# A change to a kernel

A Trainium2 kernel in raw Bass. Each change is traced through the code before it is run; then its result is given, and at the end why.

## The inputs

The reference program's inputs, by name, type and shape:

~~~text
x: float32 [8, 100, 2048]
ctx_4096: float32 [8, 722, 2048]
g_xattn: float32 [1]
g_ffn: float32 [1]
L0_ffn_qweight: int32 [2048, 1536]
L0_ffn_weight_scale: float32 [2048, 1]
L0_ffn_weight_zero_point: float32 [2048, 1]
L0_ffn_bias: float32 [2048]
~~~

## The kernel

This version passes the check below. Parts that the changes do not touch are left out, as marked.

~~~python
from contextlib import ExitStack
import concourse.bass as bass
from concourse import mybir
F32 = mybir.dt.float32
F32R = mybir.dt.float32r
F16 = mybir.dt.float16
I32 = mybir.dt.int32
U16 = mybir.dt.uint16
ALU = mybir.AluOpType
ACT = mybir.ActivationFunctionType
AX = mybir.AxisListType
EPS = 1e-5
X_SCALE = 256.0
BIAS16 = 1024 + 32
def flamingo_block(nc, x, ctx_in, g_xattn, g_ffn, qweight, wscale, wzero, wbias, out):
    B, R, D = x.shape
    K = ctx_in.shape[1]
    N, WP = qweight.shape
    P = 128
    CH = D // P
    GW = K // 2
    assert K % 2 == 0 and GW <= 512 and R <= P
    ROWS = [P, P, GW - 2 * P] * 2
    FIRST = [0, P, 2 * P, GW, GW + P, GW + 2 * P]
    NT = len(ROWS)
    NCH = D // 512
    G4 = D // 4
    LAST = B - 1
    RING = 5
    HALVED = 5
    PAIRS = 3
    ORDER = [0, 1, 2, 5, 3, 4]
    LAST_ORDER = [0, 1, 5, 3, 2, 4]
    AHEAD = 3
    MW = GW + GW % 2
    NB = N // 512
    MT = -(-B * R // P)
    MROWS = [min(P, B * R - m * P) for m in range(MT)]
    RT = 4
    EARLY = (LAST * R) // P
    TAIL = MROWS[-1]
    STRIPS = P // 32
    assert TAIL <= 32 and CH % STRIPS == 0 and EARLY == MT - 2
    with ExitStack() as stack:
        def sb(name, shape, dt=F32):
            return stack.enter_context(nc.sbuf_tensor(name, shape, dt))
        def psum(name, shape):
            return stack.enter_context(nc.psum_tensor(name, shape, F32))
        def sem(name):
            return stack.enter_context(nc.semaphore(name))
        x1_dram = nc.dram_tensor("x1_scratch", (B, R, D), F32, kind="Internal").ap()
        rows_dram = nc.dram_tensor("rows_scratch", (B * R, D), F32, kind="Internal").ap()
        rs_dram = nc.dram_tensor("rs_scratch", (B * R, 1), F32, kind="Internal").ap()
        x1_rows = x1_dram.rearrange("b r d -> (b r) d")
        out_rows = out.rearrange("b r n -> (b r) n")
        raw = sb("raw", [P, 2, NT, D])
        xT_tail = sb("xT_tail", [P, 2, CH, 32], F16)
        with ExitStack() as attention:
            qT = attention.enter_context(nc.sbuf_tensor("qT", [P, 2, CH, R], F32R))
            khi, klo = (attention.enter_context(nc.sbuf_tensor(name, [P, RING, MW], F32R)) for name in ("khi", "klo"))
        consts = sb("consts", [P, 3, D])
        sb("consts_rest", [P, 736])
        assert 3 * D + 736 >= 2 * CH * R + 2 * RING * MW + 32
        xa = sb("xa", [P, D])
        xres = [sb(f"xres{k}", [P, D]) for k in range(2)]
        E = sb("E", [P, 2, GW])
        ph = sb("ph", [P, 2, HALVED, R], F32R)
        pT = sb("pT", [P, R])
        ident = sb("ident", [P, P])
        ident16 = sb("ident16", [P, P], F16)
        fold = sb("fold", [P, 32])
        fold_r = sb("fold_r", [P, 32], F32R)
        stats = sb("stats", [P, 2, NCH, 6])
        mr = sb("mr", [P, 2, 2])
        ln = sb("ln", [P, 2, 4])
        half = sb("half", [P, 1])
        soft = sb("soft", [P, 2, 4])
        shift = sb("shift", [P, 2])
        rsum = sb("rsum", [P, 2])
        rneg = sb("rneg", [P, 2])
        rs_all = sb("rs_all", [P, MT])
        gates = sb("gates", [P, 2])
        scale = sb("scale", [P, 2])
        tg = sb("tg", [P, 3])
        with ExitStack() as attention:
            vhi, vlo = (attention.enter_context(nc.sbuf_tensor(name, [P, PAIRS, D], F32R)) for name in ("vhi", "vlo"))
        with ExitStack() as ahead:
            parts_hi, parts_lo = (ahead.enter_context(nc.sbuf_tensor(name, [P, 512], F32R)) for name in ("parts_hi", "parts_lo"))
        late = sb("late", [P, 2 * PAIRS, D])
        def region(par, t, n=1):
            return raw[:, par, t:t + n, :].rearrange("p t d -> p (t d)")
        wraw = [region(0, 2 * k)[:, 0:WP].bitcast(I32) for k in range(2)]
        unp = [region(0, 1)[:, k * 1024:(k + 1) * 1024].bitcast(U16).rearrange("p (j g) -> p j g", j=4) for k in range(2)]
        WT = [region(0, 4, 2).bitcast(F16).rearrange("p (c n) -> p c n", c=CH),
              region(1, 3, 2).bitcast(F16).rearrange("p (c n) -> p c n", c=CH)]
        wn = [xa[:, k * 1024:(k + 1) * 1024].bitcast(F16) for k in range(2)]
        scB, bB, cB = (consts[:, k, :] for k in range(3))
        xrow = [xa[:, :], region(1, 2), late[:, 2, :]]
        XROW = [(0, 0), (0, 1), (1, 0), (0, 2), (2, 0), (1, 1), (0, 3)]
        xT = [b.bitcast(F16).rearrange("p (h c r) -> p h c r", h=2, c=CH)
              for b in (region(0, 3), region(1, 0), region(1, 1), late[:, 4, :], region(1, 5), xres[LAST % 2][:, :])] + [xT_tail]
        x1t = [late[:, 3, k * 512:(k + 1) * 512] for k in range(4)]
        ot = [late[:, 5, k * 512:(k + 1) * 512] for k in range(4)]
        S = psum("S", [P, 2, 512])
        S0 = psum("S0", [P, 2, 512])
        pv = [psum(f"pv{n}", [P, 512]) for n in range(2)] + [S0[:, n, :] for n in range(2)]
        T = [psum(f"T{k}", [P, 512]) for k in range(2)] + pv[0:2]
        ACC = [S[:, 0, :], S[:, 1, :]] + [b[:, :] for b in pv[0:2]] + pv[2:]
        NA = len(ACC)
        s_raw = [[sem(f"s_raw{p}{t}") for t in range(NT)] for p in range(2)]
        s_first = [[[sem(f"s_first{b}{g}{c}") for c in range(NCH)] for g in range(2)] for b in range(2)]
        s_xa0 = [sem(f"s_xa0{c}") for c in range(NCH)]
        s_xa = sem("s_xa")
        s_xres = [sem(f"s_xres{k}") for k in range(2)]
        s_gate = sem("s_gate")
        s_x1out = [sem(f"s_x1out{k}") for k in range(2)]
        s_rsout = sem("s_rsout")
        s_rsin = [sem(f"s_rsin{k}") for k in range(2)]
        s_w = [sem(f"s_w{k}") for k in range(2)]
        s_rowsout = sem("s_rowsout")
        s_xrow = [sem(f"s_xrow{k}") for k in range(3)]
        s_scB, s_bB, s_cB = sem("s_scB"), sem("s_bB"), sem("s_cB")
        s_x1t = [sem(f"s_x1t{k}") for k in range(4)]
        s_out = [sem(f"s_out{k}") for k in range(4)]
        s_id0 = sem("s_id0")
        s_id = sem("s_id")
        s_half = sem("s_half")
# ... lines 128 to 148 left out
        s_q = sem("s_q")
        s_shift = sem("s_shift")
        s_phi = sem("s_phi")
        s_vhi = sem("s_vhi")
        s_vlo = sem("s_vlo")
        s_vused = sem("s_vused")
        s_rows = sem("s_rows")
        s_rs = sem("s_rs")
# ... lines 157 to 175 left out
        FILL = {}
        fills = [0] * len(T)
        def fill(kind, i, n, first=0):
            for f in range(first, first + n):
                k = f % 4 if kind == "S" or kind == "q" and i < 2 else f % 2
                FILL[kind, i, f] = k, fills[k]
                fills[k] += 1
# ... lines 183 to 207 left out
        fill("W", RT + 3, 2)
        def bank(kind, i, f):
            return FILL[kind, i, f]
        def w_tiles_after(nb, m):
            if m == 4 and nb + 2 < NB:
                return [(nb + 2) * RT]
            if m < RT - 1 and 1 <= nb < NB - 1:
                return [(nb + 1) * RT + m + 1]
            return []
        def tile(j):
            nb, p = divmod(j, MT)
            return nb, p if nb < NB - 1 or p < MT - 2 else 2 * MT - 3 - p
        def batches_for(m):
            return -(-min(B * R, (m + 1) * P) // R)
        def halved(b):
            return HALVED if b < LAST else PAIRS
        def lo_made(eng, b, t):
            eng.wait_ge(s_vlo, b * HALVED + t + 1)
        def x1_stored(eng, n):
            for k in range(2):
                eng.wait_ge(s_x1out[k], 16 * len(range(k, n, 2)))
        block = stack.enter_context(nc.Block())
        @block.sync
        def _(sp):
            def load_ctx(b, t):
                sp.dma_start(raw[0:ROWS[t], b % 2, t, :], ctx_in[b, FIRST[t]:FIRST[t] + ROWS[t], :]).then_inc(s_raw[b % 2][t], 16)
            def used(b, t):
                if t < halved(b):
                    lo_made(sp, b, t)
                    if b == 0:
                        sp.wait_ge(s_scores, 1)
                else:
                    sp.wait_ge(s_pvt, b + 1)
            def next_x(b):
                k, u = bank("q", b - 1, 3)
                sp.wait_ge(s_turned[k], u + 1)
                sp.dma_start(xa[0:R, :], x[b]).then_inc(s_xa, 16)
            def next_xres(i):
                if i >= 2:
                    sp.wait_ge(s_rowsout, 16 * (i - 1))
                sp.dma_start(xres[i % 2][0:R, :], x[i]).then_inc(s_xres[i % 2], 16)
            def x1_out(i):
                sp.wait_ge(s_x1, i * NCH + NCH)
                sp.dma_start(x1_dram[i], xres[i % 2][0:R, :]).then_inc(s_x1out[i % 2], 16)
            def rows_out(i):
                sp.wait_ge(s_rows, i + 1)
                src = xres[i % 2 if i < LAST else 1 - i % 2]
                sp.dma_start(rows_dram[i * R:(i + 1) * R, :], src[0:R, :]).then_inc(s_rowsout, 16)
            def piece(c):
                return slice(c * 512, (c + 1) * 512)
            for c in (0, 2):
                sp.dma_start(xa[0:R, piece(c)], x[0, :, piece(c)]).then_inc(s_xa0[c], 16)
            def context_pieces(b):
                for g in range(2):
                    for c in range(NCH):
                        for t in range(3 * g, 3 * g + 3):
                            sp.dma_start(raw[0:ROWS[t], b, t, piece(c)],
                                         ctx_in[b, FIRST[t]:FIRST[t] + ROWS[t], piece(c)]).then_inc(s_first[b][g][c], 16)
            context_pieces(0)
            next_x(1)
# ... lines 268 to 286 left out
            def load_w(n):
                if n >= 2:
                    sp.wait_ge(s_u, n - 1)
                sp.dma_start(wraw[n % 2], qweight[n * P:(n + 1) * P, :]).then_inc(s_w[n % 2], 16)
            def load_rows(m):
                if m == 0:
                    k, u = bank("q", LAST, 3)
                    sp.wait_ge(s_turned[k], u + 1)
                elif m == 4:
                    sp.wait_ge(s_pv, B * NCH)
                elif XROW[m][1]:
                    k, u = bank("x", XROW.index((XROW[m][0], XROW[m][1] - 1)), 3)
                    sp.wait_ge(s_turned[k], u + 1)
                sp.wait_ge(s_rowsout, 16 * batches_for(m))
                k, u = XROW[m]
                sp.dma_start(xrow[k][0:MROWS[m], :], rows_dram[m * P:m * P + MROWS[m], :]).then_inc(s_xrow[k], 16)
            def load_x1(j):
                nb, m = tile(j)
                r = MROWS[m]
                if j == 0:
                    x1_stored(sp, LAST)
                if nb == 0 and m == EARLY:
                    x1_stored(sp, B)
                if j >= 4:
                    sp.wait_ge(s_o, j - 3)
                sp.dma_start(x1t[j % 4][0:r, :], x1_rows[m * P:m * P + r, nb * 512:(nb + 1) * 512]).then_inc(s_x1t[j % 4], 16)
# ... lines 313 to 332 left out
            load_w(RT)
            rows_out(LAST - 1)
            load_rows(3)
            load_w(RT + 1)
            load_rows(4)
            load_w(RT + 2)
            x1_out(LAST)
            for j in range(2):
                load_x1(j)
            sp.wait_ge(s_rsout, 16 * LAST)
            sp.dma_start(rs_all[:, 0:EARLY], rs_dram[0:EARLY * P, :].rearrange("(m p) o -> p (m o)", p=P),
                         allow_slow_non_contiguous=True).then_inc(s_rsin[0], 16)
            rows_out(LAST)
            for j in range(2, 4):
                load_x1(j)
            load_w(RT + 3)
            load_rows(5)
            load_rows(6)
            sp.wait_ge(s_rsout, 16 * B)
            for k in range(EARLY, MT):
                sp.dma_start(rs_all[0:MROWS[k], k:k + 1], rs_dram[k * P:k * P + MROWS[k], :],
                             allow_slow_non_contiguous=True).then_inc(s_rsin[1], 16)
            for j in range(NB * MT - 1):
                    nb, m = tile(j)
                    r = MROWS[m]
                    sp.wait_ge(s_o, j + 1)
                    sp.dma_start(out_rows[m * P:m * P + r, nb * 512:(nb + 1) * 512], ot[j % 4][0:r, :]).then_inc(s_out[j % 4], 16)
                    if j + 4 < NB * MT:
                        load_x1(j + 4)
                    if nb == 0 and m in (1, 3):
                        load_w(2 * RT + m // 2)
                    for n in w_tiles_after(nb, m):
# ... lines 365 to 368 left out
            for h in range(2):
                sp.wait_ge(s_o, j + 1 + h)
                sp.dma_start(out_rows[m * P:m * P + MROWS[m], nb * 512 + 256 * h:nb * 512 + 256 * h + 256],
                             ot[j % 4][0:MROWS[m], 256 * h:256 * h + 256]).then_inc(s_last, 16)
            for k in range(4):
                sp.wait_ge(s_out[k], 16 * len(range(k, NB * MT - 1, 4)))
            sp.wait_ge(s_last, 32)
        @block.gpsimd
        def _(pool):
# ... lines 378 to 391 left out
            def rstd(k, b):
                q = done[0]
                done[0] += 1
                vt, y0, a, c = (ln[0:R, k, i:i + 1] for i in range(4))
                to = X_SCALE if k else 1.0
                dst = mr[0:R, k, 1:2] if k or b >= 2 else scale[0:R, b:b + 1]
                pool.wait_ge(s_aggr[k], b + 1)
                pool.tensor_scalar(vt, mr[0:R, k, 1:2], EPS, None, ALU.add).then_inc(s_var, 1)
                pool.wait_ge(s_var, q + 1)
                pool.tensor_tensor(y0, vt, half[0:R, :], ALU.pow).then_inc(s_pow, 1)
                pool.wait_ge(s_pow, q + 1)
                pool.tensor_tensor(a, y0, y0, ALU.mult).then_inc(s_nt, 1)
                pool.wait_ge(s_nt, q * 4 + 1)
                pool.tensor_tensor(a, a, vt, ALU.mult).then_inc(s_nt, 1)
                pool.wait_ge(s_nt, q * 4 + 2)
                pool.tensor_scalar(c, a, -0.5 * to, 1.5 * to, ALU.mult, ALU.add).then_inc(s_nt, 1)
                pool.wait_ge(s_nt, q * 4 + 3)
                pool.tensor_tensor(dst, y0, c, ALU.mult).then_inc(s_nt, 1)
                pool.wait_ge(s_nt, q * 4 + 4)
                pool.tensor_tensor(a, mr[0:R, k, 0:1], dst, ALU.mult).then_inc(s_shift, 1)
                pool.wait_ge(s_shift, q + 1)
                pool.tensor_scalar(shift[0:R, k:k + 1], a, -1.0, None, ALU.mult).then_inc(s_rstd[k], 1)
            def context_lo(b, t):
                r = ROWS[t]
                pool.wait_ge(s_vhi, b * HALVED + t + 1)
                k = (b * HALVED + t) % PAIRS
                pool.tensor_tensor(vlo[0:r, k, :], raw[0:r, b % 2, t, :], vhi[0:r, k, :].bitcast(F32),
                                   ALU.subtract).then_inc(s_vlo, 1)
            def rs_out(i):
                pool.wait_ge(s_rows, i + 1)
                if i >= 2:
                    pool.wait_ge(s_rsout, 16 * (i - 1))
                pool.tensor_scalar(rneg[0:R, i % 2:i % 2 + 1], rsum[0:R, i % 2:i % 2 + 1], -1.0, None, ALU.mult).then_inc(s_rs, 1)
                pool.wait_ge(s_rs, i + 1)
                if i >= 1:
                    pool.wait_ge(s_rsout, 16 * i)
                pool.dma_start(rs_dram[i * R:(i + 1) * R, :], rneg[0:R, i % 2:i % 2 + 1]).then_inc(s_rsout, 16)
            rstd(0, 0)
            rstd(0, 1)
            pool.wait_ge(s_q, NCH + 1)
            for t in range(PAIRS):
                context_lo(0, t)
            for i in range(B):
                if i + 2 < B:
                    rstd(0, i + 2)
                if i == LAST - 1:
                    rstd(1, i - 1)
                for t in range(PAIRS, halved(i)):
                    context_lo(i, t)
                if i >= 1 and i != LAST - 1:
                    rstd(1, i - 1)
                if i < LAST:
                    for t in range(PAIRS):
                        context_lo(i + 1, t)
                if i >= 1:
                    rs_out(i - 1)
            rstd(1, LAST)
            rs_out(LAST)
        @block.scalar
        def _(act):
            def copied(kind, i, f, dst, src, **how):
                k, u = bank(kind, i, f)
                act.wait_ge(s_turned[k], u + 1)
                act.activation(dst, src(T[k]), ACT.Copy, **how).then_inc(s_free[k], 1)
            def queries(b, fills=range(4)):
                for f in fills:
                    k, u = bank("q", b, f)
                    act.wait_ge(s_turned[k], u + 1)
                    act.activation(qT[:, 0, 4 * f:4 * f + 4, :], T[k][:, 0:4 * R].rearrange("p (c r) -> p c r", r=R),
                                   ACT.Copy).then_inc(s_qhi, 1)
            def keys_hi(b, between):
                for f in range(2 * CH):
                    if f in between:
                        between[f]()
                    k, u = bank("S", b, f)
                    act.wait_ge(s_turned[k], u + 1)
                    act.activation(khi[:, (b * 2 * CH + f) % RING, 0:GW], T[k][:, 0:GW], ACT.Copy).then_inc(s_khi, 1)
            def context_hi(b, t):
                n = b * HALVED + t
                if n >= PAIRS:
                    was, tile = divmod(n - PAIRS, HALVED)
                    if tile == ORDER[-1]:
                        act.wait_ge(s_pv, was * NCH + NCH)
                    else:
                        act.wait_ge(s_vused, was * (HALVED - 1) + tile + 1)
                act.activation(vhi[0:ROWS[t], n % PAIRS, :], raw[0:ROWS[t], b % 2, t, :], ACT.Copy).then_inc(s_vhi, 1)
            def ln1_norm(b):
                act.wait_ge(s_rstd[0], b + 1)
                act.activation(xa[0:R, :], xa[0:R, :], ACT.Identity, bias=shift[0:R, 0:1], scale=mr[0:R, 0, 1:2]).then_inc(s_q, 1)
            def ln2_norm(b):
                act.wait_ge(s_rstd[1], b + 1)
                if b < LAST:
                    act.wait_ge(s_x1out[b % 2], 16 * (b // 2) + 16)
                else:
                    act.wait_ge(s_rowsout, 16 * LAST)
                if b >= 2:
                    act.wait_ge(s_rs, b - 1)
                dst = xres[b % 2 if b < LAST else 1 - b % 2]
                act.activation(dst[0:R, :], xres[b % 2][0:R, :], ACT.Identity, bias=shift[0:R, 1:2], scale=mr[0:R, 1, 1:2],
                               accum_out=rsum[0:R, b % 2:b % 2 + 1]).then_inc(s_rows, 1)
            def exps(b):
                if b >= 1:
                    k, u = bank("P", b - 1, 1)
                    act.wait_ge(s_turned[k], u + 1)
                act.wait_ge(s_nmax, b + 1)
                act.activation(E[0:R, :, :], (S if b else S0)[0:R, :, 0:GW], ACT.Exp, bias=soft[0:R, b % 2, 0:1],
                               scale=scale[0:R, b:b + 1] if b < 2 else 1.0, accum_out=soft[0:R, b % 2, 1:2]).then_inc(s_exp, 1)
            def probs(b):
                k, u = bank("P", b, 0)
                act.wait_ge(s_turned[k], u + 1)
                act.activation(ph[:, 0, 0:2, :], T[k][:, 0:2 * R].rearrange("p (t r) -> p t r", r=R), ACT.Copy)
                act.activation(ph[0:ROWS[2], 0, 2, :], T[k][0:ROWS[2], 2 * R:3 * R], ACT.Copy).then_inc(s_phi, 1)
                k, u = bank("P", b, 1)
                act.wait_ge(s_turned[k], u + 1)
                if b >= 1:
                    act.wait_ge(s_pv, b * NCH)
                src = T[k][:, 0:2 * R].rearrange("p (t r) -> p t r", r=R)
                if b < LAST:
                    act.activation(pT[0:ROWS[5], :], T[k][0:ROWS[5], 2 * R:3 * R], ACT.Copy)
                    act.activation(ph[:, 0, 3:5, :], src, ACT.Copy).then_inc(s_phi, 1)
                else:
                    act.activation(E[:, :, 0:R], src, ACT.Copy).then_inc(s_phi, 1)
            def rows_hi(m, half):
                if m == 5:
                    x1_stored(act, B)
                r = MROWS[m]
                for f in (2 * half, 2 * half + 1):
                    k, u = bank("x", m, f)
                    act.wait_ge(s_turned[k], u + 1)
                    act.activation(xT[m][:, 0, 4 * f:4 * f + 4, :], T[k][:, :].rearrange("p (c r) -> p c r", r=r),
                                   ACT.Copy).then_inc(s_hi, 1)
            def tail_hi():
                k, u = bank("x", MT - 1, 0)
                act.wait_ge(s_turned[k], u + 1)
                act.activation(xT[MT - 1][:, 0, :, :], T[k][:, :].rearrange("p (c r) -> p c r", r=TAIL), ACT.Copy).then_inc(s_hi, 1)
            def weights(n):
                nb, rt = divmod(n, RT)
                for f in range(2):
                    copied("W", n, f, WT[nb % 2][:, 8 * f:8 * f + 8, rt * P:(rt + 1) * P],
                           lambda t: t[:, :].bitcast(F16).rearrange("p (c n) -> p c n", n=P), bias=-float(BIAS16))
            def weights_exact(n):
                if n >= 2 * RT + 2:
                    act.wait_ge(s_wt[(n - 2) % RT], 16 * ((n - 2) // RT - 1))
                act.wait_ge(s_u, n + 1)
                act.activation(wn[n % 2], unp[n % 2].rearrange("p j g -> p (j g)").bitcast(F16), ACT.Copy,
                               bias=-float(BIAS16)).then_inc(s_wn, 1)
            def weights_turned(n):
                nb, rt = divmod(n, RT)
                act.wait_ge(s_y, (nb - 1) * MT)
                act.wait_ge(s_wn, n - 2 * RT + 1)
                act.dma_start_transpose(WT[nb % 2][:, :, rt * P:(rt + 1) * P], wn[n % 2]).then_inc(s_wt[rt], 16)
            def strips(nb):
                if nb == 0:
                    act.wait_ge(s_fold, 1 + STRIPS)
                    act.activation(fold_r[:, :], fold[:, :], ACT.Copy).then_inc(s_fold_r, 1)
                else:
                    act.wait_ge(s_y, nb * MT)
                act.wait_ge(s_strips, nb + 1)
                j = nb * MT + MT - 1 - (nb == NB - 1)
                act.activation(parts_hi[:, :], ACC[j % NA][:, :], ACT.Copy).then_inc(s_parts_hi, 1)
            for c in (1, 3):
                act.dma_start(xa[0:R, c * 512:(c + 1) * 512], x[0, :, c * 512:(c + 1) * 512]).then_inc(s_xa0[c], 16)
            queries(0)
            keys_hi(0, {17: lambda: context_hi(0, 0), 22: lambda: context_hi(0, 1), 27: lambda: context_hi(0, 2)})
            queries(1)
            act.dma_start(xa[0:R, :], x[2]).then_inc(s_xa, 16)
            def first_exps():
                exps(0)
                act.wait_ge(s_gate, 32)
                act.activation(tg[:, 0:2], gates[:, :], ACT.Tanh).then_inc(s_tanh, 1)
            for i in range(LAST):
                between = {}
                if i == 0:
                    between[7] = first_exps
                if i >= 1:
# ... lines 567 to 621 left out
        def _(dve):
            def stats_piece(k, b, src, c):
                dve.bn_stats(stats[0:R, k, c, :], src[0:R, c * 512:(c + 1) * 512]).then_inc(s_stat[k], 1)
            def mean_and_variance(k, b):
                dve.wait_ge(s_stat[k], b * NCH + NCH)
                if k == 0 and b in (1, 2):
                    dve.wait_ge(s_rstd[0], b)
                if b >= 1:
                    dve.wait_ge(s_rows if k else s_q, b if k else NCH + b - 1)
                dve.bn_aggr(mr[0:R, k, :], stats[0:R, k, :, :].rearrange("p a b -> p (a b)")).then_inc(s_aggr[k], 1)
            def ln1_stats(b, c):
                if b == 0:
                    dve.wait_ge(s_xa0[c], 16)
                elif c == 0:
                    dve.wait_ge(s_xa, 16 * b)
                stats_piece(0, b, xa, c)
                if c == NCH - 1:
                    mean_and_variance(0, b)
            def centred(b):
                dve.wait_ge(s_aggr[0], b + 1)
                for p in [xa[0:R, c * 512:(c + 1) * 512] for c in range(NCH)] if b == 0 else [xa[0:R, :]]:
                    dve.tensor_scalar(p, p, mr[0:R, 0, 0:1], None, ALU.subtract).then_inc(s_q, 1)
            def row_max(b):
                dve.wait_ge(s_scores, b + 1)
                nmax = soft[0:R, b % 2, 0:1]
                scores = S if b else S0
                if b >= 2:
                    dve.tensor_reduce(nmax, scores[0:R, :, 0:GW], AX.XY, ALU.max, negate=True).then_inc(s_nmax, 1)
                else:
                    dve.tensor_reduce(nmax, scores[0:R, :, 0:GW], AX.XY, ALU.max, negate=True).then_inc(s_max, 1)
                    dve.wait_ge(s_max, b + 1)
                    dve.wait_ge(s_rstd[0], b + 1)
                    dve.tensor_scalar(nmax, nmax, scale[0:R, b:b + 1], None, ALU.mult).then_inc(s_nmax, 1)
            def coef(b):
                dve.wait_ge(s_exp, b + 1)
                dve.reciprocal(soft[0:R, b % 2, 2:3], soft[0:R, b % 2, 1:2]).then_inc(s_rcp, 1)
                if b == 0:
                    dve.wait_ge(s_tanh, 1)
                dve.wait_ge(s_rcp, b + 1)
                dve.tensor_scalar(soft[0:R, b % 2, 3:4], soft[0:R, b % 2, 2:3], tg[0:R, 0:1], None, ALU.mult).then_inc(s_coef, 1)
            def residual(i):
                dve.wait_ge(s_xres[i % 2], 16 * (i // 2) + 16)
                dve.wait_ge(s_coef, i + 1)
                for n in range(NCH):
                    dve.wait_ge(s_pv, i * NCH + n + 1)
                    piece = xres[i % 2][0:R, n * 512:(n + 1) * 512]
                    dve.scalar_tensor_tensor(out=piece, in0=pv[n][0:R, :], scalar=soft[0:R, i % 2, 3:4], in1=piece,
                                             op0=ALU.mult, op1=ALU.add).then_inc(s_x1, 1)
            def ln2_stats(i):
                dve.wait_ge(s_x1, i * NCH + NCH)
                for c in range(NCH):
                    stats_piece(1, i, xres[i % 2], c)
                mean_and_variance(1, i)
            def probs_lo(b):
# ... lines 676 to 683 left out
                if b == LAST:
                    dve.tensor_copy(pT[0:ROWS[5], :], T[k][0:ROWS[5], 2 * R:3 * R]).then_inc(s_free[k], 1)
                    return
                dve.tensor_tensor(ph[:, 1, 3:5, :], T[k][:, 0:2 * R].rearrange("p (t r) -> p t r", r=R),
                                  ph[:, 0, 3:5, :].bitcast(F32), ALU.subtract).then_inc(s_free[k], 1)
            def rows_lo(m, half):
                r = MROWS[m]
                for f in (2 * half, 2 * half + 1):
                    k, u = bank("x", m, f)
                    dve.wait_ge(s_hi, 4 * m + f + 1)
                    hi, lo = (xT[m][:, h, 4 * f:4 * f + 4, :] for h in range(2))
                    dve.tensor_tensor(lo, T[k][:, :].rearrange("p (c r) -> p c r", r=r), hi, ALU.subtract).then_inc(s_free[k], 1)
            def tail_lo():
                k, u = bank("x", MT - 1, 0)
                dve.wait_ge(s_hi, 4 * (MT - 1) + 1)
                hi, lo = (xT[MT - 1][:, h, :, :] for h in range(2))
                dve.tensor_tensor(lo, T[k][:, :].rearrange("p (c r) -> p c r", r=TAIL), hi, ALU.subtract).then_inc(s_free[k], 1)
            def unpack_piece(n, k):
# ... lines 702 to 716 left out
                else:
                    dve.wait_ge(s_u1, n + 1)
                    dve.tensor_scalar(unp[n % 2][:, 1, :], unp[n % 2][:, 1, :], 0x6400, None,
                                      ALU.bitwise_or).then_inc(s_u, 1)
            def unpack(n):
                for k in range(5):
                    unpack_piece(n, k)
            def scale_and_bias():
                dve.wait_ge(s_scB, 16)
                dve.tensor_scalar(scB, scB, tg[:, 2:3], None, ALU.mult).then_inc(s_k, 1)
                dve.wait_ge(s_bB, 16)
                dve.tensor_scalar(bB, bB, tg[:, 1:2], None, ALU.mult).then_inc(s_consts, 1)
            def shares():
                dve.wait_ge(s_cB, 16)
                dve.wait_ge(s_k, 1)
                dve.scalar_tensor_tensor(out=cB, in0=cB, scalar=32.0, in1=scB, op0=ALU.subtract, op1=ALU.mult).then_inc(s_consts, 1)
            def before(j):
                nb, m = tile(j)
                r, cols, t = MROWS[m], slice(nb * 512, (nb + 1) * 512), x1t[j % 4]
                if j == 0:
                    dve.wait_ge(s_consts, 2)
                    dve.wait_ge(s_rsin[0], 16)
                if nb == 0 and m == EARLY:
                    dve.wait_ge(s_rsin[1], 16 * (MT - EARLY))
                dve.wait_ge(s_x1t[j % 4], 16 * (j // 4) + 16)
                dve.scalar_tensor_tensor(out=t[0:r, :], in0=cB[0:r, cols], scalar=rs_all[0:r, m:m + 1], in1=t[0:r, :],
                                         op0=ALU.mult, op1=ALU.add).then_inc(s_e1, 1)
                dve.wait_ge(s_e1, j + 1)
                dve.tensor_tensor(t[0:r, :], t[0:r, :], bB[0:r, cols], ALU.add).then_inc(s_e2, 1)
            def after(j):
                nb, m = tile(j)
                r, o = MROWS[m], ot[j % 4]
                if j >= 4:
                    dve.wait_ge(s_out[j % 4], 16 * (j // 4))
                halves = 2 if j == NB * MT - 1 else 1
                w = 512 // halves
                for h in range(halves):
                    part, cols = slice(h * w, (h + 1) * w), slice(nb * 512 + h * w, nb * 512 + (h + 1) * w)
                    dve.wait_ge(s_y, j + 1 + h)
                    dve.tensor_tensor(o[0:r, part], ACC[(j + h) % NA][0:r, part], scB[0:r, cols], ALU.mult).then_inc(s_mul, 1)
                    dve.wait_ge(s_mul, j + 1 + h)
                    dve.wait_ge(s_e2, j + 1)
                    dve.tensor_tensor(o[0:r, part], o[0:r, part], x1t[j % 4][0:r, part], ALU.add).then_inc(s_o, 1)
            def strips_lo(nb):
                j = nb * MT + MT - 1 - (nb == NB - 1)
                dve.wait_ge(s_parts_hi, nb + 1)
                dve.tensor_tensor(parts_lo[:, :], ACC[j % NA][:, :], parts_hi[:, :].bitcast(F32), ALU.subtract).then_inc(s_parts, 1)
            def queries_lo(b, fills=range(4)):
                for f in fills:
                    k, u = bank("q", b, f)
                    dve.wait_ge(s_qhi, 4 * b + f + 1)
                    dve.tensor_tensor(qT[:, 1, 4 * f:4 * f + 4, :], T[k][:, 0:4 * R].rearrange("p (c r) -> p c r", r=R),
                                      qT[:, 0, 4 * f:4 * f + 4, :].bitcast(F32), ALU.subtract).then_inc(s_free[k], 1)
            def keys_lo(b, between):
                for f in range(2 * CH):
                    if f in between:
                        between[f]()
                    k, u = bank("S", b, f)
                    slot = (b * 2 * CH + f) % RING
                    dve.wait_ge(s_khi, b * 2 * CH + f + 1)
                    dve.tensor_tensor(klo[:, slot, 0:GW], T[k][:, 0:GW], khi[:, slot, 0:GW].bitcast(F32),
                                      ALU.subtract).then_inc(s_free[k], 1)
            dve.memset(khi[:, :, GW:MW].bitcast(F32), 0.0).then_inc(s_pad, 1)
            dve.memset(klo[:, :, GW:MW].bitcast(F32), 0.0).then_inc(s_pad, 1)
            def pieces_of(b, first, step):
                return {first + step * c: lambda c=c: ln1_stats(b, c) for c in range(NCH)}
            def first_coef():
                coef(0)
                dve.tensor_scalar(tg[:, 2:3], tg[:, 1:2], 1.0 / X_SCALE, None, ALU.mult).then_inc(s_tg, 1)
                dve.wait_ge(s_tg, 1)
            for c in range(NCH):
# ... lines 788 to 863 left out
        def _(pe):
            def turn(kind, i, f, blocks):
                k, u = bank(kind, i, f)
                if u >= 1:
                    pe.wait_ge(s_free[k], u)
                for dst, src, n in blocks:
                    last = pe.transpose(dst(T[k]), src, ident[0:n, 0:n])
                last.then_inc(s_turned[k], 1)
            def written(kind, i, f):
                k, u = bank(kind, i, f)
                pe.wait_ge(s_free[k], u + 1)
            def at(j, width, r=P):
                return lambda t: t[0:r, j * width:(j + 1) * width]
            def queries(b, fills=range(4)):
                for f in fills:
                    if b == 0:
                        pe.wait_ge(s_q, f + 1)
                    elif f == 0:
                        pe.wait_ge(s_q, b + NCH)
                    turn("q", b, f, [(at(j, R), xa[0:R, (4 * f + j) * P:(4 * f + j + 1) * P], R) for j in range(4)])
            def scores(b, between={}):
                into = S if b else S0
                for f in range(2 * CH + AHEAD):
                    if f in between:
                        between[f]()
                    if f < 2 * CH:
# ... lines 890 to 892 left out
                        elif b >= 2 and c == 0:
                            for t in range(3):
                                pe.wait_ge(s_raw[b % 2][3 * g + t], 16 * (b // 2))
                        if b >= 2 and f in (2, 3):
                            pe.wait_ge(s_x1, (b - 2) * NCH + f - 1)
                        turn("S", b, f, [(lambda s, t=t: s[:, t * P:t * P + ROWS[t]],
                                          raw[0:ROWS[t], b % 2, 3 * g + t, c * P:(c + 1) * P], ROWS[t]) for t in range(3)])
# ... lines 900 to 914 left out
            def probs(b):
                pe.wait_ge(s_exp, b + 1)
                for f in range(2):
                    turn("P", b, f, [(at(t, R, ROWS[t]), E[0:R, f, t * P:t * P + ROWS[t]], R) for t in range(3)])
            def attend(b, between={}):
                seen = set()
                for o, t in enumerate(ORDER if b < LAST else LAST_ORDER):
# ... lines 922 to 930 left out
                    if t < halved(b):
# ... lines 932 to 939 left out
                        for a, n in steps:
# ... lines 941 to 943 left out
                            if first and a == 0 and b >= 1:
                                pe.wait_ge(s_x1, (b - 1) * NCH + n + 1)
                            last = pe.matmul(pv[n][0:R, :], ph[0:r, p, t, :], v[0:r, k, n * 512:(n + 1) * 512],
                                             start=(first and a == 0), stop=(final and a == 2))
# ... lines 948 to 962 left out
            def normed(m, fills):
                r = MROWS[m]
                if 0 in fills:
                    pe.wait_ge(s_xrow[XROW[m][0]], 16 * XROW[m][1] + 16)
                for f in fills:
                    n = 512 // r
                    turn("x", m, f, [(at(j, r), xrow[XROW[m][0]][0:r, 4 * gb * P + q:4 * (gb + 1) * P:4], r)
                                     for j in range(n) for q, gb in [divmod(n * f + j, G4 // P)]])
            def weights(n):
                if n == 0:
                    pe.wait_ge(s_id, 2)
                pe.wait_ge(s_u, n + 1)
                for f in range(2):
                    k, u = bank("W", n, f)
                    pe.wait_ge(s_free[k], u)
                    for c in range(8 * f, 8 * f + 8):
                        q, gb = divmod(c, G4 // P)
                        last = pe.transpose(T[k][:, :].bitcast(F16)[:, (c % 8) * P:(c % 8 + 1) * P],
                                            unp[n % 2][:, q, gb * P:(gb + 1) * P].bitcast(F16), ident16[:, :])
                    last.then_inc(s_turned[k], 1)
            def multiply(nb, m, between={}):
# ... lines 984 to 997 left out
                elif j < NA:
                    pe.wait_ge(s_x1, LAST * NCH + j - 1)
                else:
                    pe.wait_ge(s_mul, j - NA + 1)
# ... lines 1002 to 1014 left out
            def multiply_tail(nb):
                j = nb * MT + MT - 1 - (nb == NB - 1)
                if nb == 0:
                    written("x", MT - 1, 0)
                pe.wait_ge(s_mul, j - NA + 1)
                for c in range(0, CH, STRIPS):
                    for h in range(2):
                        for k in range(STRIPS):
                            last = pe.matmul(ACC[j % NA][32 * k:32 * k + TAIL, :], xT[MT - 1][:, h, c + k, :],
                                             WT[nb % 2][:, c + k, :], start=(c == 0 and h == 0),
                                             stop=(c == CH - STRIPS and h == 1), tile_position=(0, 32 * k))
                last.then_inc(s_strips, 1)
            def add_strips(nb):
                j = nb * MT + MT - 1 - (nb == NB - 1)
                pe.wait_ge(s_parts, nb + 1)
                if nb == 0:
                    pe.wait_ge(s_fold_r, 1)
                pe.matmul(ACC[j % NA][0:TAIL, :], fold_r[:, 0:TAIL], parts_hi[:, :], start=True, stop=False)
                pe.matmul(ACC[j % NA][0:TAIL, :], fold_r[:, 0:TAIL], parts_lo[:, :], start=False, stop=True).then_inc(s_y, 1)
            pe.wait_ge(s_id, 1)
            for _ in range(30):
# ... lines 1036 to 1066 left out
_INS = ["x", "ctx_4096", "g_xattn", "g_ffn", "L0_ffn_qweight", "L0_ffn_weight_scale", "L0_ffn_weight_zero_point", "L0_ffn_bias"]
def kernel(**inputs):
# ... lines 1069 to 1073 left out
    for name in _INS:
        a = np.ascontiguousarray(inputs[name])
        arrays[f"in_{name}"] = a
        args.append(nc.dram_tensor(f"in_{name}", a.shape, mybir.dt.from_np(a.dtype), kind="ExternalInput").ap())
    shape = np.asarray(inputs["x"]).shape
    args.append(nc.dram_tensor("out_y", shape, F32, kind="ExternalOutput").ap())
# ... lines 1080 to 1083 left out
~~~

## The check

Each version is built for the chip and then run in the instruction-level simulator with its race detector on. The run must end, and the outputs must be finite and agree with the reference within bounds. A version can fail by a data race, a semaphore race, a deadlock, NaN or inf, wrong values, a read of memory that it has not written, or a refusal by the build. The simulator fills memory that was never written with NaN and refuses most reads of bytes that still belong to an earlier tile. The race detector takes semaphore waits and drains, with what follows from them, as order. Queue order serves between TensorE's matmuls and transposes, except in the row-tile case below; on another engine it does not order a compute instruction's write after an earlier compute instruction's read, whatever the distance. It also counts as data races, when nothing orders them, two engines on one PSUM bank and 32-partition quadrant, reads included; two matmuls from different row tiles of one tiling mode into one bank and quadrant; and two Pool instructions in which different Q7 cores both read or both write the same 16 partitions, the cores being counted from each operand's start partition. A wait on an engine's compute instruction covers its earlier compute instructions. Most reads of SBUF or PSUM bytes last written under another tensor's name are refused, padding included.

## Change 1, to the kernel above

~~~diff
--- before.py
+++ after.py
@@ -49,11 +49,10 @@
         def sem(name):
             return stack.enter_context(nc.semaphore(name))
         x1_dram = nc.dram_tensor("x1_scratch", (B, R, D), F32, kind="Internal").ap()
-        rows_dram = nc.dram_tensor("rows_scratch", (B * R, D), F32, kind="Internal").ap()
-        rs_dram = nc.dram_tensor("rs_scratch", (B * R, 1), F32, kind="Internal").ap()
+        rows_dram = nc.dram_tensor("rows_scratch", (B * R, D + 1), F32, kind="Internal").ap()
         x1_rows = x1_dram.rearrange("b r d -> (b r) d")
         out_rows = out.rearrange("b r n -> (b r) n")
-        raw = sb("raw", [P, 2, NT, D])
+        raw = sb("raw", [P, 2, NT, D + 8])
         xT_tail = sb("xT_tail", [P, 2, CH, 32], F16)
         with ExitStack() as attention:
             qT = attention.enter_context(nc.sbuf_tensor("qT", [P, 2, CH, R], F32R))
@@ -61,8 +60,8 @@
         consts = sb("consts", [P, 3, D])
         sb("consts_rest", [P, 736])
         assert 3 * D + 736 >= 2 * CH * R + 2 * RING * MW + 32
-        xa = sb("xa", [P, D])
-        xres = [sb(f"xres{k}", [P, D]) for k in range(2)]
+        xa = sb("xa", [P, D + 8])
+        xres = [sb(f"xres{k}", [P, D + 8]) for k in range(2)]
         E = sb("E", [P, 2, GW])
         ph = sb("ph", [P, 2, HALVED, R], F32R)
         pT = sb("pT", [P, R])
@@ -76,8 +75,6 @@
         half = sb("half", [P, 1])
         soft = sb("soft", [P, 2, 4])
         shift = sb("shift", [P, 2])
-        rsum = sb("rsum", [P, 2])
-        rneg = sb("rneg", [P, 2])
         rs_all = sb("rs_all", [P, MT])
         gates = sb("gates", [P, 2])
         scale = sb("scale", [P, 2])
@@ -87,18 +84,19 @@
         with ExitStack() as ahead:
             parts_hi, parts_lo = (ahead.enter_context(nc.sbuf_tensor(name, [P, 512], F32R)) for name in ("parts_hi", "parts_lo"))
         late = sb("late", [P, 2 * PAIRS, D])
-        def region(par, t, n=1):
-            return raw[:, par, t:t + n, :].rearrange("p t d -> p (t d)")
+        def region(par, t, n=1, more=0):
+            return raw[:, par, t:t + n, :].rearrange("p t d -> p (t d)")[:, 0:n * D + more]
         wraw = [region(0, 2 * k)[:, 0:WP].bitcast(I32) for k in range(2)]
         unp = [region(0, 1)[:, k * 1024:(k + 1) * 1024].bitcast(U16).rearrange("p (j g) -> p j g", j=4) for k in range(2)]
         WT = [region(0, 4, 2).bitcast(F16).rearrange("p (c n) -> p c n", c=CH),
               region(1, 3, 2).bitcast(F16).rearrange("p (c n) -> p c n", c=CH)]
         wn = [xa[:, k * 1024:(k + 1) * 1024].bitcast(F16) for k in range(2)]
         scB, bB, cB = (consts[:, k, :] for k in range(3))
-        xrow = [xa[:, :], region(1, 2), late[:, 2, :]]
+        xrow = [xa[:, 0:D + 1], region(1, 2, 1, 1),
+                late[:, 1:3, :].rearrange("p t d -> p (t d)")[:, D - 8:2 * D - 7]]
         XROW = [(0, 0), (0, 1), (1, 0), (0, 2), (2, 0), (1, 1), (0, 3)]
         xT = [b.bitcast(F16).rearrange("p (h c r) -> p h c r", h=2, c=CH)
-              for b in (region(0, 3), region(1, 0), region(1, 1), late[:, 4, :], region(1, 5), xres[LAST % 2][:, :])] + [xT_tail]
+              for b in (region(0, 3), region(1, 0), region(1, 1), late[:, 4, :], region(1, 5), xres[LAST % 2][:, 0:D])] + [xT_tail]
         x1t = [late[:, 3, k * 512:(k + 1) * 512] for k in range(4)]
         ot = [late[:, 5, k * 512:(k + 1) * 512] for k in range(4)]
         S = psum("S", [P, 2, 512])
@@ -114,8 +112,6 @@
         s_xres = [sem(f"s_xres{k}") for k in range(2)]
         s_gate = sem("s_gate")
         s_x1out = [sem(f"s_x1out{k}") for k in range(2)]
-        s_rsout = sem("s_rsout")
-        s_rsin = [sem(f"s_rsin{k}") for k in range(2)]
         s_w = [sem(f"s_w{k}") for k in range(2)]
         s_rowsout = sem("s_rowsout")
         s_xrow = [sem(f"s_xrow{k}") for k in range(3)]
@@ -230,7 +226,7 @@
         @block.sync
         def _(sp):
             def load_ctx(b, t):
-                sp.dma_start(raw[0:ROWS[t], b % 2, t, :], ctx_in[b, FIRST[t]:FIRST[t] + ROWS[t], :]).then_inc(s_raw[b % 2][t], 16)
+                sp.dma_start(raw[0:ROWS[t], b % 2, t, 0:D], ctx_in[b, FIRST[t]:FIRST[t] + ROWS[t], :]).then_inc(s_raw[b % 2][t], 16)
             def used(b, t):
                 if t < halved(b):
                     lo_made(sp, b, t)
@@ -241,18 +237,18 @@
             def next_x(b):
                 k, u = bank("q", b - 1, 3)
                 sp.wait_ge(s_turned[k], u + 1)
-                sp.dma_start(xa[0:R, :], x[b]).then_inc(s_xa, 16)
+                sp.dma_start(xa[0:R, 0:D], x[b]).then_inc(s_xa, 16)
             def next_xres(i):
                 if i >= 2:
                     sp.wait_ge(s_rowsout, 16 * (i - 1))
-                sp.dma_start(xres[i % 2][0:R, :], x[i]).then_inc(s_xres[i % 2], 16)
+                sp.dma_start(xres[i % 2][0:R, 0:D], x[i]).then_inc(s_xres[i % 2], 16)
             def x1_out(i):
                 sp.wait_ge(s_x1, i * NCH + NCH)
-                sp.dma_start(x1_dram[i], xres[i % 2][0:R, :]).then_inc(s_x1out[i % 2], 16)
+                sp.dma_start(x1_dram[i], xres[i % 2][0:R, 0:D]).then_inc(s_x1out[i % 2], 16)
             def rows_out(i):
                 sp.wait_ge(s_rows, i + 1)
                 src = xres[i % 2 if i < LAST else 1 - i % 2]
-                sp.dma_start(rows_dram[i * R:(i + 1) * R, :], src[0:R, :]).then_inc(s_rowsout, 16)
+                sp.dma_start(rows_dram[i * R:(i + 1) * R, :], src[0:R, 0:D + 1]).then_inc(s_rowsout, 16)
             def piece(c):
                 return slice(c * 512, (c + 1) * 512)
             for c in (0, 2):
@@ -297,6 +293,8 @@
                 elif XROW[m][1]:
                     k, u = bank("x", XROW.index((XROW[m][0], XROW[m][1] - 1)), 3)
                     sp.wait_ge(s_turned[k], u + 1)
+                if XROW[m][1] and m > 1:
+                    sp.wait_ge(s_rs, XROW.index((XROW[m][0], XROW[m][1] - 1)) + 1)
                 sp.wait_ge(s_rowsout, 16 * batches_for(m))
                 k, u = XROW[m]
                 sp.dma_start(xrow[k][0:MROWS[m], :], rows_dram[m * P:m * P + MROWS[m], :]).then_inc(s_xrow[k], 16)
@@ -339,19 +337,12 @@
             x1_out(LAST)
             for j in range(2):
                 load_x1(j)
-            sp.wait_ge(s_rsout, 16 * LAST)
-            sp.dma_start(rs_all[:, 0:EARLY], rs_dram[0:EARLY * P, :].rearrange("(m p) o -> p (m o)", p=P),
-                         allow_slow_non_contiguous=True).then_inc(s_rsin[0], 16)
             rows_out(LAST)
             for j in range(2, 4):
                 load_x1(j)
             load_w(RT + 3)
             load_rows(5)
             load_rows(6)
-            sp.wait_ge(s_rsout, 16 * B)
-            for k in range(EARLY, MT):
-                sp.dma_start(rs_all[0:MROWS[k], k:k + 1], rs_dram[k * P:k * P + MROWS[k], :],
-                             allow_slow_non_contiguous=True).then_inc(s_rsin[1], 16)
             for j in range(NB * MT - 1):
                     nb, m = tile(j)
                     r = MROWS[m]
@@ -415,17 +406,12 @@
                 r = ROWS[t]
                 pool.wait_ge(s_vhi, b * HALVED + t + 1)
                 k = (b * HALVED + t) % PAIRS
-                pool.tensor_tensor(vlo[0:r, k, :], raw[0:r, b % 2, t, :], vhi[0:r, k, :].bitcast(F32),
+                pool.tensor_tensor(vlo[0:r, k, :], raw[0:r, b % 2, t, 0:D], vhi[0:r, k, :].bitcast(F32),
                                    ALU.subtract).then_inc(s_vlo, 1)
-            def rs_out(i):
-                pool.wait_ge(s_rows, i + 1)
-                if i >= 2:
-                    pool.wait_ge(s_rsout, 16 * (i - 1))
-                pool.tensor_scalar(rneg[0:R, i % 2:i % 2 + 1], rsum[0:R, i % 2:i % 2 + 1], -1.0, None, ALU.mult).then_inc(s_rs, 1)
-                pool.wait_ge(s_rs, i + 1)
-                if i >= 1:
-                    pool.wait_ge(s_rsout, 16 * i)
-                pool.dma_start(rs_dram[i * R:(i + 1) * R, :], rneg[0:R, i % 2:i % 2 + 1]).then_inc(s_rsout, 16)
+            def row_sums(m):
+                k, u = XROW[m]
+                pool.wait_ge(s_xrow[k], 16 * u + 16)
+                pool.tensor_scalar(rs_all[0:MROWS[m], m:m + 1], xrow[k][0:MROWS[m], D:D + 1], -1.0, None, ALU.mult).then_inc(s_rs, 1)
             rstd(0, 0)
             rstd(0, 1)
             pool.wait_ge(s_q, NCH + 1)
@@ -443,10 +429,12 @@
                 if i < LAST:
                     for t in range(PAIRS):
                         context_lo(i + 1, t)
-                if i >= 1:
-                    rs_out(i - 1)
+                if i == LAST:
+                    for m in range(EARLY - 2):
+                        row_sums(m)
             rstd(1, LAST)
-            rs_out(LAST)
+            for m in range(EARLY - 2, MT):
+                row_sums(m)
         @block.scalar
         def _(act):
             def copied(kind, i, f, dst, src, **how):
@@ -474,21 +462,19 @@
                         act.wait_ge(s_pv, was * NCH + NCH)
                     else:
                         act.wait_ge(s_vused, was * (HALVED - 1) + tile + 1)
-                act.activation(vhi[0:ROWS[t], n % PAIRS, :], raw[0:ROWS[t], b % 2, t, :], ACT.Copy).then_inc(s_vhi, 1)
+                act.activation(vhi[0:ROWS[t], n % PAIRS, :], raw[0:ROWS[t], b % 2, t, 0:D], ACT.Copy).then_inc(s_vhi, 1)
             def ln1_norm(b):
                 act.wait_ge(s_rstd[0], b + 1)
-                act.activation(xa[0:R, :], xa[0:R, :], ACT.Identity, bias=shift[0:R, 0:1], scale=mr[0:R, 0, 1:2]).then_inc(s_q, 1)
+                act.activation(xa[0:R, 0:D], xa[0:R, 0:D], ACT.Identity, bias=shift[0:R, 0:1], scale=mr[0:R, 0, 1:2]).then_inc(s_q, 1)
             def ln2_norm(b):
                 act.wait_ge(s_rstd[1], b + 1)
                 if b < LAST:
                     act.wait_ge(s_x1out[b % 2], 16 * (b // 2) + 16)
                 else:
                     act.wait_ge(s_rowsout, 16 * LAST)
-                if b >= 2:
-                    act.wait_ge(s_rs, b - 1)
                 dst = xres[b % 2 if b < LAST else 1 - b % 2]
-                act.activation(dst[0:R, :], xres[b % 2][0:R, :], ACT.Identity, bias=shift[0:R, 1:2], scale=mr[0:R, 1, 1:2],
-                               accum_out=rsum[0:R, b % 2:b % 2 + 1]).then_inc(s_rows, 1)
+                act.activation(dst[0:R, 0:D], xres[b % 2][0:R, 0:D], ACT.Identity, bias=shift[0:R, 1:2], scale=mr[0:R, 1, 1:2],
+                               accum_out=dst[0:R, D:D + 1]).then_inc(s_rows, 1)
             def exps(b):
                 if b >= 1:
                     k, u = bank("P", b - 1, 1)
@@ -554,7 +540,7 @@
             queries(0)
             keys_hi(0, {17: lambda: context_hi(0, 0), 22: lambda: context_hi(0, 1), 27: lambda: context_hi(0, 2)})
             queries(1)
-            act.dma_start(xa[0:R, :], x[2]).then_inc(s_xa, 16)
+            act.dma_start(xa[0:R, 0:D], x[2]).then_inc(s_xa, 16)
             def first_exps():
                 exps(0)
                 act.wait_ge(s_gate, 32)
@@ -639,7 +625,7 @@
                     mean_and_variance(0, b)
             def centred(b):
                 dve.wait_ge(s_aggr[0], b + 1)
-                for p in [xa[0:R, c * 512:(c + 1) * 512] for c in range(NCH)] if b == 0 else [xa[0:R, :]]:
+                for p in [xa[0:R, c * 512:(c + 1) * 512] for c in range(NCH)] if b == 0 else [xa[0:R, 0:D]]:
                     dve.tensor_scalar(p, p, mr[0:R, 0, 0:1], None, ALU.subtract).then_inc(s_q, 1)
             def row_max(b):
                 dve.wait_ge(s_scores, b + 1)
@@ -735,9 +721,8 @@
                 r, cols, t = MROWS[m], slice(nb * 512, (nb + 1) * 512), x1t[j % 4]
                 if j == 0:
                     dve.wait_ge(s_consts, 2)
-                    dve.wait_ge(s_rsin[0], 16)
-                if nb == 0 and m == EARLY:
-                    dve.wait_ge(s_rsin[1], 16 * (MT - EARLY))
+                if nb == 0:
+                    dve.wait_ge(s_rs, m + 1)
                 dve.wait_ge(s_x1t[j % 4], 16 * (j // 4) + 16)
                 dve.scalar_tensor_tensor(out=t[0:r, :], in0=cB[0:r, cols], scalar=rs_all[0:r, m:m + 1], in1=t[0:r, :],
                                          op0=ALU.mult, op1=ALU.add).then_inc(s_e1, 1)
~~~

### Trace

**Step 1. The hunks in order.**
- `rows_dram` widens to D+1 columns; `rs_dram`, `rsum`, `rneg`, `s_rsout` and `s_rsin` go.
- `raw`, `xa` and `xres` get 8 more columns per row.
- `region` takes `more`; `xrow[0..2]` become D+1 wide; `xrow[2]` now starts 8 columns before `late[:, 2]`; `xT[5]` takes `0:D`.
- SP: `0:D` slices; `rows_out` stores D+1 columns; `load_rows` gains a wait on `s_rs` under `XROW[m][1] and m > 1`; the `rs_all` loads go.
- Pool: `rs_out` is replaced by `row_sums(m)`, three calls in trip `i == LAST`, the rest after `rstd(1, LAST)`.
- ACT: `ln2_norm` accumulates into `dst[0:R, D:D + 1]` and loses its `s_rs` wait. The rest are slices.
- DVE: `centred` is sliced; `before` waits `s_rs >= m + 1` when `nb == 0`.

**Step 2. Sizes.** `XROW` has 7 entries, so MT = 7 and EARLY = 5. `xT` of one region holds 2·CH·128 fp16, which fits D = 2048, CH = 16, NCH = 4. A tail of 32 rows gives B·R = 800; R = 100, B = 8, LAST = 7 fit the EARLY assert and are used below.

**Step 3. Space.** Growth is 12·32 + 32 + 64 = 480 bytes, less 16 for `rsum` and `rneg`. With GW near 364 (the most that the `consts_rest` assert allows), the sum is: raw 98304, xT_tail 2048, consts 24576, consts_rest 2944, xa 8192, xres 16384, E 2912, ph 4000, pT 400, identities and folds 1024, stats 192, small ones about 164, late 49152. That is 210292, and 210756 after. The Trainium skill's SBUF page gives about 208 KiB usable. About 2 KB stay free, so rounding of a dozen small tensors fits.

**Step 4. Do the padded views still name the right bytes?** `region(0, 4, 2)` flattens 2·2056 contiguous columns and keeps 4096: tile 4 with its pad, and tile 5 up to column 2039. `region(1, 3, 2)` does likewise from tile 3. Their offsets are 4·8224 = 32896 and 9·8224 = 74016 bytes, multiples of 32, so the DMA transpose's 32-byte rule holds relative to the tensor's start. `region(1, 2, 1, 1)` ends at column 2048 of tile 2, before `WT[1]`. No overlap arises.

**Step 5. `xrow[2]`.** It covers `late` columns 2048 + 2040 = 4088 to 6136. `x1t` starts at 6144. The eight columns below 4096 lie over vhi slot 1; `load_rows(4)` waits `s_pv >= B * NCH`, and the final attend matmuls come after the Pool reads of vhi. `parts_hi` and `parts_lo` lie at 0 to 1023. Closed by that `s_pv` wait.

**Step 6. Is the sum column written before it is stored, and free before it is rewritten?** `ln2_norm(b)` writes columns 0:D and D, incrementing `s_rows`; `rows_out` waits `s_rows >= i + 1`. For b = 2, `next_xres(2)` waits `s_rowsout >= 16`, so batch 0's store is finished; the chain `s_xres`, `s_x1`, `s_aggr[1]`, `s_rstd[1]` brings that to ACT. A middle trip b = 4 waits for 48. For b = 7 the destination is `xres[0]` and ACT waits `16 * LAST` itself. The removed `s_rs` wait protected only `rsum`. Closed.

**Step 7. `row_sums` operands.** Pool reads SBUF and writes SBUF, one column, starting at partition 0. Each source is D+1 wide and is filled by the DMA whose count `16 * u + 16` is awaited. `normed` slices end at 2048, so the transposes ignore column D. Legal.

**Step 8. Who keeps column D of a reused row buffer until Pool has read it?** The users of `xa` are m = 0, 1, 3, 6 (`XROW` second entries 0, 1, 2, 3), those of `xrow[1]` are m = 2, 5. Evaluating the new condition:
- m = 3: previous user is 1, wait `s_rs >= 2`. `row_sums(1)` done.
- m = 5: previous user is 2, wait `s_rs >= 3`. Done.
- m = 6: previous user is 3, wait `s_rs >= 4`. Done.
- m = 1: `m > 1` is false, so no `s_rs` wait.

For m = 1 the remaining waits are `s_turned` of ("x", 0, 3) and `s_rowsout >= 16 * 3`. The DMA writes `xa[0:128, 0:2049]`, column 2048 included. `row_sums(0)` reads `xa[0:128, 2048:2049]`.

**Step 9. Can either wait imply that read?** The `s_turned` wait covers PE reads of `normed(0)`, which start on `s_xrow[0] >= 16`, the very event that releases `row_sums(0)`; PE and Pool are then parallel readers. The `s_rowsout` wait covers stores of batches 0 to 2. Neither descends from `row_sums(0)`.

**Step 10. Could an unprinted line order them?** Lines 313 to 332 of SP, and parts of PE and ACT, are left out. On Pool, `row_sums(1)` follows `row_sums(0)` directly and first waits `s_xrow[0] >= 32`, which needs `load_rows(1)` finished. So no later Pool signal can precede that DMA without a cycle; only the increment of `s_rs` to 1 could carry the order. The printed waits on it are `load_rows(3)`, `(5)`, `(6)` and DVE's `before`. `before(0)` has its tile from `load_x1(0)`, which SP issues after `load_rows(3)` and `load_rows(4)`; `load_rows(3)` needs m = 1 already turned. All come too late. No hunk adds another `s_rs` wait.

**Step 11. Consequence.** Pool reaches `row_sums(0)` only after `rstd(1, 6)`, which waits for batch 6's x1 statistics, so the read may be late. If the DMA lands first, `rs_all[:, 0]` takes m = 1's sums; in any schedule the pair is unordered. The overview page of the Trainium skill says engines are independent processors that synchronize only through semaphores.

**Step 12. Remaining places.** `wn` uses only `xa` columns 0 to 2047, so `row_sums(6)` keeps its column. SP reaches `load_rows(6)` after `rows_out(LAST)`, whose `s_rows` follows `rstd(1, LAST)`; the `s_rs >= 4` wait then needs only `row_sums(3)`, whose rows are loaded earlier. Whether `row_sums(0..2)` ahead of `rstd(1, LAST)` could close a cycle depends on lines left out; the printed lines show none. `before` waits `s_rs >= m + 1` in Pool's order 0 to 6, and later column blocks follow on DVE.

**Step 13. Weighing.** The certain fault is the write of `xa[:, D]` by `load_rows(1)` against Pool's read in `row_sums(0)`, unordered on every schedule. Wrong values are possible only as its consequence, and a deadlock is unsupported by printed lines. The forecast is a data race.

Verdict before the run: it fails with a data race (chance of passing: 7 in 100).

### Result

The version failed with a data race.

~~~text
RaceCondition: Single-core race (core 0)
READ(xa) without proper synchronization with prior op WRITE(xa) that updates s_xrow0 to 32, but this READ only waited on s_xrow0 >= 16. The prior op is SDMA packets on HWDGE queue of SP (qSPDynamicHW) engines 0,1,2,3,4,5,6,7,8,9,10,11,12,13,14,15 (#120 on engine 0).
Prior Instruction I-244 :  SP DMACopy wait:S[s_rowsout]>=48 out=[dt.float32@xa_set:[[2056, 128], [1, 2049]]] in=[dt.float32@rows_scratch_set+262272:[[2049, 128], [1, 2049]]] queue=qSPDynamicHW mode=Copy oob_is_err=True cce_op=AluOpType.bypass single_packet=False ant_dge_precooked=True  update:S[s_xrow0]+=16
Current Instruction I-766 :  PL TensorScalarPtr wait:S[s_xrow0]>=16 out=[dt.float32@rs_all_set:[[7, 128], [1, 1]]] in=[dt.float32@xa_set+2048:[[2056, 128], [1, 1]], -1] op0=AluOpType.mult reverse0=False op1=AluOpType.bypass reverse1=False apply_transpose=False is_tensor_scalar_addr=False is_scalar_tensor_tensor=False is_tensor_tensor_scan=False negate_second_output=False  update:S[s_rs]++1
~~~

## Trying a fix

Steps 8 to 10 found this fault: I-244 is `load_rows(1)` (`s_rowsout` 48, `s_xrow0` to 32), I-766 is `row_sums(0)` at `xa` column 2048. A repair must order them or separate their bytes. Separation is chosen, since a wait inside left-out SP work might deadlock; seven pad columns are spare.

~~~diff
--- before.py
+++ after.py
@@ -96,4 +96,6 @@
                 late[:, 1:3, :].rearrange("p t d -> p (t d)")[:, D - 8:2 * D - 7]]
         XROW = [(0, 0), (0, 1), (1, 0), (0, 2), (2, 0), (1, 1), (0, 3)]
+        def row_view(m):
+            return xa[:, 7:D + 8] if m == 0 else xrow[XROW[m][0]]
         xT = [b.bitcast(F16).rearrange("p (h c r) -> p h c r", h=2, c=CH)
               for b in (region(0, 3), region(1, 0), region(1, 1), late[:, 4, :], region(1, 5), xres[LAST % 2][:, 0:D])] + [xT_tail]
@@ -298,5 +300,5 @@
                 sp.wait_ge(s_rowsout, 16 * batches_for(m))
                 k, u = XROW[m]
-                sp.dma_start(xrow[k][0:MROWS[m], :], rows_dram[m * P:m * P + MROWS[m], :]).then_inc(s_xrow[k], 16)
+                sp.dma_start(row_view(m)[0:MROWS[m], :], rows_dram[m * P:m * P + MROWS[m], :]).then_inc(s_xrow[k], 16)
             def load_x1(j):
                 nb, m = tile(j)
@@ -412,5 +414,5 @@
                 k, u = XROW[m]
                 pool.wait_ge(s_xrow[k], 16 * u + 16)
-                pool.tensor_scalar(rs_all[0:MROWS[m], m:m + 1], xrow[k][0:MROWS[m], D:D + 1], -1.0, None, ALU.mult).then_inc(s_rs, 1)
+                pool.tensor_scalar(rs_all[0:MROWS[m], m:m + 1], row_view(m)[0:MROWS[m], D:D + 1], -1.0, None, ALU.mult).then_inc(s_rs, 1)
             rstd(0, 0)
             rstd(0, 1)
@@ -952,5 +954,5 @@
                 for f in fills:
                     n = 512 // r
-                    turn("x", m, f, [(at(j, r), xrow[XROW[m][0]][0:r, 4 * gb * P + q:4 * (gb + 1) * P:4], r)
+                    turn("x", m, f, [(at(j, r), row_view(m)[0:r, 4 * gb * P + q:4 * (gb + 1) * P:4], r)
                                      for j in range(n) for q, gb in [divmod(n * f + j, G4 // P)]])
             def weights(n):
~~~

Tile 0 now fills `xa` columns 7 to 2055, so its sums lie at 2055, beyond the 2049 columns of any later load. PE and Pool use the same shifted view. No wait, count or space is added, and `load_rows(1)` still follows tile 0's transposes, which orders its increments after the counted 16. The remaining risk is a left-out use of `xrow[0]` for tile 0, or a second fault that the race hid. A pass is likely. Chance of passing: 84 in 100.

The patched version passed the check.

The run confirms that separate bytes suffice: with tile 0 shifted, the check finds no race, deadlock or wrong value. It was not run on a chip. The patch cures the fault and adds no wait; it gives up only the common layout of `xa`, as tile 0 now starts at column 7. That a wait might deadlock was a guess at left-out SP lines. No other printed place needs the mend.

## Why change 1 failed

A refill must follow every reader of the bytes it overwrites, or leave those bytes alone. The change gave the `xa` rows a second reader, Pool, but its guard `if XROW[m][1] and m > 1:` exempts the first refill.

The kernel before the change kept the sums in `rsum` and `rs_dram`; Pool did not read these rows, so `s_turned` sufficed.

A chip would be exposed too: the Trainium skill's overview says engines synchronize only through semaphores.

The trace in hindsight. The forecast was right, and for the right cause. Step 8 decided it: it evaluated the new guard for m = 1, 3, 5 and 6 and found only m = 1 without an `s_rs` wait; steps 9 and 10 ruled out the other orders. Step 10's argument through Pool's own order leaves only the increment of `s_rs` to 1 to carry the order; that no left-out line orders the load after the read through it is shown by the message, not by the printed lines. Step 12 left open a cycle from sums ahead of `rstd(1, LAST)`. The patched version keeps `row_sums(0)`, `row_sums(1)` and `row_sums(2)` there and passes, so for its own waits that doubt is settled. What the run does not show is the same place together with an `s_rs` wait in `load_rows(1)`.

To carry over. When a change gives a reused row buffer a second reader on another engine, evaluate the refill's guard for each load that reuses the buffer, the first reuse included, and check that the refill is ordered after the new read, by its own waits or by earlier ones on its queue, or that it leaves the bytes of that read alone.
